# A change to a kernel

A Trainium2 kernel in raw Bass for eight cores. Each change is traced through the code before it is run; then its result is given, and at the end why.

## The inputs

From the reference program:

~~~python
kernel_name = 'mk_seq_postln_d1_jaxref_2048_a02b2d'
def setup_inputs(seed: int = 0):
    np.random.seed(seed)
    _w = jnp.asarray
    def _L0_attn_setup():
        import jax, jax.numpy as jnp
        import numpy as np
        B, S, D, H = (4, 2048, 2048, 16)
        DH = D // H
        key = jax.random.key(seed)
        ks = jax.random.split(key, 11)
        p = 0.02
        return {'x': jax.random.normal(ks[0], (B, S, D), jnp.float32), 'Wq': jax.random.normal(ks[1], (D, D), jnp.float32) * p, 'bq': jax.random.normal(ks[2], (D,), jnp.float32) * p, 'Wk': jax.random.normal(ks[3], (D, D), jnp.float32) * p, 'bk': jax.random.normal(ks[4], (D,), jnp.float32) * p, 'Wv': jax.random.normal(ks[5], (D, D), jnp.float32) * p, 'bv': jax.random.normal(ks[6], (D,), jnp.float32) * p, 'Wo': jax.random.normal(ks[7], (D, D), jnp.float32) * p, 'bo': jax.random.normal(ks[8], (D,), jnp.float32) * p, 'spiral_weight': jax.random.normal(ks[9], (H,), jnp.float32), 'helix_rotation': jax.random.normal(ks[10], (D,), jnp.float32)}
    _L0_attn_in = _L0_attn_setup()
    def _L0_ffn_setup():
        import jax, jax.numpy as jnp
        import numpy as np
        L, N, E, H, K = (2048, 8, 2048, 8192, 8)
        key = jax.random.key(seed)
        ks = jax.random.split(key, 6)
        return {'x': jax.random.normal(ks[0], (L, N, E), dtype=jnp.float32), 'proj1': jax.random.normal(ks[1], (H, E), dtype=jnp.float32) * 0.02, 'proj1_bias': jax.random.normal(ks[2], (H,), dtype=jnp.float32) * 0.02, 'proj2': jax.random.normal(ks[3], (E, H), dtype=jnp.float32) * 0.02, 'proj2_bias': jax.random.normal(ks[4], (E,), dtype=jnp.float32) * 0.02, 'gate_w': jax.random.normal(ks[5], (E, K), dtype=jnp.float32)}
    _L0_ffn_in = _L0_ffn_setup()
    _d = {
        "L0_attn_x": _L0_attn_in["x"],
        "L0_attn_Wq": _L0_attn_in["Wq"],
        "L0_attn_bq": _L0_attn_in["bq"],
        "L0_attn_Wk": _L0_attn_in["Wk"],
        "L0_attn_bk": _L0_attn_in["bk"],
        "L0_attn_Wv": _L0_attn_in["Wv"],
        "L0_attn_bv": _L0_attn_in["bv"],
        "L0_attn_Wo": _L0_attn_in["Wo"],
        "L0_attn_bo": _L0_attn_in["bo"],
        "L0_attn_spiral_weight": _L0_attn_in["spiral_weight"],
        "L0_attn_helix_rotation": _L0_attn_in["helix_rotation"],
        "L0_ffn_proj1": _L0_ffn_in["proj1"],
        "L0_ffn_proj1_bias": _L0_ffn_in["proj1_bias"],
        "L0_ffn_proj2": _L0_ffn_in["proj2"],
        "L0_ffn_proj2_bias": _L0_ffn_in["proj2_bias"],
        "L0_ffn_gate_w": _L0_ffn_in["gate_w"],
    }
    _x0 = _d["L0_attn_x"]
    _d["L0_attn_x"] = jax.random.normal(jax.random.fold_in(jax.random.key(seed), 1), (4, 2048, 2048), dtype=_x0.dtype)
    del _x0
    return _d
~~~

## The kernel

This version passes the check below. Parts that the changes do not touch are left out, as marked.

~~~python
import contextlib
import math
import numpy as np
import concourse.bass as bass
import concourse.mybir as mybir
from concourse.bass_utils import run_bass_kernel_spmd
F32 = mybir.dt.float32
BF16 = mybir.dt.bfloat16
AF = mybir.ActivationFunctionType
ALU = mybir.AluOpType
AX = mybir.AxisListType
PI = math.pi
# ... lines 13 to 21 left out
ROUNDS = []
# ... lines 23 to 48 left out
    return sum(is_h(x) for x in range(r))
# ... lines 50 to 52 left out
BANK_OF = {1: 0, 6: 0, 4: 1, 2: 1, 3: 2, 5: 2, 7: 3}
R_OFF = [16384, 18432, 10240, 12288, 6144, 8192, 0, 2048]
V_SEQ = ([(0, b) for b in range(8)] + [(1, b) for b in range(8)]
         + [(0, b) for b in range(8, 16)] + [(1, b) for b in range(8, 16)]
         + [(c, b) for c in (2, 3) for b in range(16)])
# ... lines 58 to 83 stand in the diff
    return (18 * h - (h > 0) - (h == 15) + tc + (h > 0 and tc > 2)
            + (h < 14 and tc > norm_step(h)))
def build():
# ... lines 87 to 93 stand in the diff
    wu = nc.dram_tensor("wu", [64, 128, 4096], F32, kind="ExternalInput").ap()
    bvr = nc.dram_tensor("bvr", [1, 2048], F32, kind="ExternalInput").ap()
    bor = nc.dram_tensor("bor", [1, 2048], F32, kind="ExternalInput").ap()
    b2r = nc.dram_tensor("b2r", [1, 2048], F32, kind="ExternalInput").ap()
    b1b = nc.dram_tensor("b1b", [128, 64], F32, kind="ExternalInput").ap()
# ... lines 99 to 104 stand in the diff
    with contextlib.ExitStack() as ctx:
        def sbuf(name, shape, dt, **kw):
            return ctx.enter_context(nc.sbuf_tensor(name, shape, dt, **kw))
        def sem(name):
            return ctx.enter_context(nc.semaphore(name))
        H = sbuf("H", [128, 65536], BF16)
        X = sbuf("X", [128, 16384], BF16)
        W = sbuf("W", [128, 12288], BF16)
        wslab = [W[:, i * 2048:(i + 1) * 2048] for i in range(6)]
        b2_bc = sbuf("b2_bc", [128, 2048], F32)
        bo_bc = sbuf("bo_bc", [128, 2048], F32)
        xpieces = sbuf("xpieces", [128, 1024], F32)
# ... lines 117 to 125 left out
        qbuf = [X[:, 4096 + i * 1024:5120 + i * 1024] for i in range(2)]
# ... lines 127 to 132 left out
        sq_q = X[:, 15360:16384]
        wk = [wslab[0], H[:, 63488:65536]]
        wv1 = [H[:, 55296 + i * 2048:57344 + i * 2048] for i in range(4)]
# ... lines 136 to 183 left out
        hid_s = [W[:, 7168:7680], W[:, 10752:11264], H[:, 44032:44544], H[:, 31744:32256],
                 H[:, 32256:32768]]
# ... lines 186 to 189 left out
            return {1: p[:, 1], 2: p[:, 0], 3: hid(q)[:, 3], 4: hid(q)[:, 0], 5: hid_s[q % 5],
                    6: hid(q)[:, 2], 7: hid(q)[:, 1]}[m]
# ... lines 192 to 197 stand in the diff
            x = res(s).rearrange("p (e h c) -> p e h c", h=2, c=256)
            return (x[:, :, 0], x[:, :, 1]) if s < 4 else (x[:, :, 1], x[:, :, 0])
# ... lines 200 to 207 left out
        sinv = sbuf("sinv", [128, 16], F32)
        cosv = sbuf("cosv", [128, 16], F32)
        qsc = sbuf("qsc", [128, 16], F32)
        bqs = sbuf("bqs", [128, 16], F32)
        bks = sbuf("bks", [128, 16], F32)
# ... lines 213 to 215 left out
        ident_sb = sbuf("ident_sb", [128, 128], BF16)
        xpiece = [xpieces[:, i * 512:(i + 1) * 512] for i in range(2)]
        kbuf = [kbuf2[i % 2] for i in range(15)] + [xpieces[:].bitcast(BF16)]
# ... lines 219 to 226 left out
        ps = ctx.enter_context(nc.psum_tensor("ps", [128, 4096], F32))
        bank = [ps[:, i * 512:(i + 1) * 512] for i in range(8)]
# ... lines 229 to 233 left out
        def fbank(r, i, n=1):
            o = (4 * (r % 2) + i) * 512
            return ps[:, o:o + 512 * n]
# ... lines 237 to 244 left out
        def x1_t(s, i):
            return X[:].rearrange("p (i c) -> p i c", c=1024)[:, 8 * i:8 * i + 8, half(s, 128)]
        def outer(r):
            o = 2048 * (r % 2)
            return ps[:, o:o + 2048].rearrange("p (b c) -> p b c", b=4)[:, 0:4:3]
        s_bias, s_late = sem("s_bias"), sem("s_late")
        s_bo = sem("s_bo")
        s_bv = [sem("s_bv0"), sem("s_bv1")]
# ... lines 253 to 263 stand in the diff
        s_wo = [sem(f"s_wo{i}") for i in range(16)]
        s_xb = [sem(f"s_xb{i}") for i in range(3)]
# ... lines 266 to 272 stand in the diff
        pe_wo = sem("pe_wo")
        pe_m4, pe_m3, pe_m2 = sem("pe_m4"), sem("pe_m3"), sem("pe_m2")
# ... lines 275 to 281 stand in the diff
        a_s4, a_u, a_c, a_h = sem("a_s4"), sem("a_u"), sem("a_c"), sem("a_h")
        a_early = sem("a_early")
        a_sd2, a_out = sem("a_sd2"), sem("a_out")
        d_trig, d_const, d_v = sem("d_trig"), sem("d_const"), sem("d_v")
# ... lines 286 to 298 left out
        def x_t(c, i):
            return H[:, c * 8192 + i * 512:c * 8192 + (i + 1) * 512]
# ... lines 301 to 303 left out
        def half(i, n=1024):
            return slice(i * n, (i + 1) * n)
        block = ctx.enter_context(nc.Block())
        @block.sync
        def _(e):
            e.dma_start(out=consts_sb[:], in_=consts[:]).then_inc(s_bias, 16)
            def load_bv(c):
                e.dma_start(out=bv_bc[c % 2],
                            in_=bvr[:, half(c, 512)].to_broadcast([128, 512]),
                            ).then_inc(s_bv[c % 2], 16)
# ... lines 314 to 321 stand in the diff
                if i == 5:
                    e.wait_ge(d_v, 24)
                    load_bv(2)
                if i == 20:
                    e.wait_ge(d_v, 32)
# ... lines 327 to 336 left out
                                in_=xpiece[(i - 1) % 2]).then_inc(s_xbo[(i - 1) % 2], 16)
# ... lines 338 to 344 stand in the diff
                            in_=xbo_scr[s * 128:(s + 1) * 128, :]).then_inc(s_xb[s], 16)
            e.wait_ge(d_norm, 16)
            e.dma_start(out=b2v, in_=b2r.to_broadcast([128, 2048])).then_inc(s_b2, 16)
# ... lines 348 to 366 left out
            def store(s, c0, c1):
                e.dma_start(out=out[s * 128:(s + 1) * 128, c0:c1],
                            in_=res(s)[:, c0:c1]).then_inc(s_out, 16)
# ... lines 370 to 378 left out
        def _(e):
            def load(dst, src, done):
                e.dma_start(out=dst, in_=src, max_dma_last_dim=8192).then_inc(done, 16)
            for g in range(4):
                if g == 1:
                    e.wait_ge(s_x[4], 16)
                load(H[:, half(g, 2048)], xtc[g], s_x[g])
                if g == 1:
                    e.wait_ge(s_wv1[0], 16)
                load(wslab[2 + g], wvc[g], s_wv[g])
                if g == 0:
                    e.wait_ge(s_x[0], 16)
                load(H[:, half(4 + g, 2048)], xtc[4 + g], s_x[4 + g])
# ... lines 392 to 403 stand in the diff
                    e.dma_start(out=rec_scr[:], in_=rec4[0:128:32, :]).then_inc(s_rst, 16)
# ... lines 405 to 421 stand in the diff
                        load(wslab[2 + g], wvc[8 + g], s_wv[g])
                if h == 9:
                    e.wait_ge(pe_v, 48)
                    for g in range(4):
                        load(wslab[2 + g], wvc[12 + g], s_wv[g])
                if h == 12:
                    e.wait_ge(pe_av, 192)
                    for d in range(4):
                        load(wo_sb[d], won[d], s_wo[d])
                if h == 13:
                    e.wait_ge(pe_v, 64)
# ... lines 433 to 442 stand in the diff
                if n == 62:
                    load(w62[0], wu[n, :, 0:3072], s_w[4])
                    load(w62[1], wu[n, :, 3072:4096], s_w[4])
                else:
                    load(X[:, 0:4096] if n == 63 else w_raw[slot(n)], wu[n], s_w[slot(n)])
# ... lines 448 to 450 left out
            e.wait_ge(d_v, 64)
# ... lines 452 to 468 left out
        def _(t):
# ... lines 470 to 478 stand in the diff
                                w[:, half(i % 4, 512)],
# ... lines 480 to 486 stand in the diff
                for c in range(4):
                    ins = t.matmul(dst[32 * c:32 * c + 32, 512:768],
                                   ones_sq_sb[:, 0:32], sq_q[:, half(c, 256)],
                                   start=True, stop=True)
                ins.then_inc(pe_nsum, 1)
# ... lines 492 to 495 left out
            t.wait_ge(s_x[0], 16)
            for _ in range(6):
                t.matmul(bank[7], H[:, half(0, 128)], H[:, half(0, 512)], start=True, stop=True)
            for g in range(4):
                for a in range(16):
                    c, blk = V_SEQ[a]
                    if a == 0:
                        t.wait_ge(s_x[g], 16)
                        t.wait_ge(s_wv[g], 16)
                    if a == 4:
                        t.wait_ge(s_x[4 + g], 16)
                    if a == 8:
                        t.wait_ge(s_wv1[g], 16)
                    if g == 3 and a >= 8:
                        t.wait_ge(d_v, a - 7)
                    elif g > 0 or a >= 8:
                        t.wait_ge(d_part, 16 * g + a - 7)
                    for i in range(4 * g, 4 * g + 4):
                        ins = v_mm(c, blk, i, a % 8, 4 * g, 4 * g + 4)
# ... lines 515 to 555 stand in the diff
                j, i = divmod(u, 16)
                kind, hd, c = job(h, j)
                b = JOB_BANK[job(h, j)]
# ... lines 559 to 588 stand in the diff
            def fill(h, u0, u1):
                for u in range(u0, u1):
                    filler(h, u)
            def p_v(n):
# ... lines 593 to 596 left out
                if h % 4 == 0 and tc in (0, 12, 13, 14, 15):
                    t.wait_ge(d_v, V_POS[h // 4, max(11, tc)] + 1)
                for sc in range(2):
                    ins = t.matmul(bank[4 + sc], v_blk(h // 4, tc)[:, half(h % 4, 128)],
                                   pbuf[n % 3][:, half(sc, 512)],
                                   start=(tc == 0), stop=(tc == 15))
                ins.then_inc(pe_av, 1)
            def denom(h, dst):
                t.wait_ge(d_hl, h + 1)
                if h < 13:
                    for part in range(2):
                        for c in range(4):
                            ins = t.matmul(dst[32 * c:32 * c + 32, 0:256], ones_sq_sb[:, 0:32],
                                           hl[:, half(4 * part + c, 256)],
                                           start=(part == 0), stop=(part == 1))
                    ins.then_inc(pe_den, 1)
                    return
                for sc in range(2):
                    for part in range(2):
                        ins = t.matmul(dst[:, half(sc, 512)], ones_sq_sb[:],
                                       hl[:, half(2 * part + sc, 512)],
                                       start=(part == 0), stop=(part == 1))
                ins.then_inc(pe_den, 1)
# ... lines 620 to 622 left out
            def wo_mm(s, d, c):
                ins = t.matmul(bank[s * 4 + c], pool_a[d][:, half(s, 128)],
                               wo_sb[d][:, half(c, 512)], start=(d == 0), stop=(d == 15))
                if d == 15:
                    ins.then_inc(pe_wo, 1)
            def wo_fill(d):
                wo_ready(d)
# ... lines 630 to 637 stand in the diff
                    if n == 1:
                        t.wait_ge(d_nprod, 1)
                    elif tc == 3 and h > 0:
                        t.wait_ge(a_exp, n)
                    elif tc == 4 and h > 0:
                        t.wait_ge(a_den, h)
                    elif tc == norm_step(h) + 1 and h < 14:
# ... lines 645 to 649 left out
                    for sc in range(2):
                        ins = t.matmul(pair[k % 2][:, half(sc, 512)],
# ... lines 652 to 654 left out
                    ins.then_inc(pe_sc, 1)
# ... lines 656 to 826 left out
            def group(g, k0, k1):
                s, e = GROUPS[g]
                for k in range(k0, k1):
                    h = hid(28 + k // 2)[:, ((3, 1) if s < 4 else (2, 0))[k % 2]]
                    ins = t.matmul(end_bank(g), h[:, half(s % 4, 128)], tile_of(60 + e, k),
# ... lines 832 to 852 left out
        def _(a):
            a.wait_ge(d_trig, 1)
            a.activation(out=sinv[:], in_=w_sb[:], func=AF.Sin)
            a.drain()
# ... lines 857 to 885 stand in the diff
                    a.wait_ge(d_norm, h)
                a.activation(out=avraw if h < 15 else avraw15, in_=ps_av, func=AF.Copy).then_inc(a_av, 1)
            def denom_out(h, src):
                a.wait_ge(pe_den, h + 1)
                if h < 13:
                    a.activation(out=rec4[:], in_=src[:, 0:256], func=AF.Copy).then_inc(a_den, 1)
                else:
# ... lines 893 to 904 stand in the diff
            for h in range(16):
                for tc in range(16):
# ... lines 907 to 912 left out
                    a.wait_ge(pe_sc, n + 1)
                    a.activation(out=pbuf[n % 3], in_=pair[turn(h, tc) % 2], func=AF.Exp,
                                 bias=neg_b[:, h:h + 1]).then_inc(a_exp, 1)
# ... lines 916 to 919 left out
                    for j in range(jobs(h)):
                        kind, hd, c = job(h, j)
                        if job_ends(h, j) == tc and kind == "k":
                            if (hd, c) == (15, 0):
# ... lines 924 to 942 stand in the diff
                a.wait_ge(d_x1bf, s + 1)
                a.activation(out=xb[s % 3], in_=xb[s % 3], func=AF.Identity,
                             scale=ln_rs[s][:], bias=ln_nm[s][:]).then_inc(a_x1, 1)
            def deviation(s):
                a.wait_ge(d_mv1, s + 1)
                a.activation(out=ln_sd[s][:], in_=ln_mv[s][:, 1:2], func=AF.Sqrt,
                             bias=eps_sb[:]).then_inc(a_sd1, 1)
            def turned_out(s, i):
                a.wait_ge(pe_xt, 2 * s + i + 1)
                a.activation(out=x1_t(s, i), in_=turned(s, i).rearrange("p (i c) -> p i c", c=128),
                             func=AF.Copy).then_inc(a_xt, 1)
# ... lines 954 to 963 left out
            def s4_copy(r):
# ... lines 965 to 967 left out
                a.activation(out=s4(r), in_=fbank(r, 1), func=AF.Copy).then_inc(a_s4, 1)
            def u_copy(r):
# ... lines 970 to 972 left out
                a.activation(out=fbank(r, 3), in_=fbank(r, 0), func=AF.Copy).then_inc(a_u, 1)
# ... lines 974 to 979 left out
            def c_copy(r):
# ... lines 981 to 983 left out
                if r < 2:
                    a.activation(out=sc_buf[r][:, 512:1024], in_=fbank(r, 2),
                                 func=AF.Copy).then_inc(a_c, 1)
                else:
                    a.activation(out=sc_buf[r % 2], in_=fbank(r, 1, 2),
                                 func=AF.Copy).then_inc(a_c, 1)
            def bias(r, k):
# ... lines 991 to 993 left out
            def gelu_second(r):
# ... lines 995 to 997 left out
                if r < 2:
                    a.activation(out=h[:, 0], in_=fbank(r, 0), func=AF.Gelu,
                                 bias=bias(r, 1)).then_inc(a_h, 1)
                else:
                    a.activation(out=h[:, 0:2], in_=fbank(r, 0, 2), func=AF.Gelu,
                                 bias=bias(r, 1)).then_inc(a_h, 1)
            def gelu_first(r):
                a.activation(out=hid(n_h(r))[:, 2:4], in_=fbank(r, 2, 2), func=AF.Gelu,
                             bias=bias(r, 0)).then_inc(a_h, 1)
# ... lines 1007 to 1011 left out
            for r in range(2):
                a.wait_ge(pe_m2, r + 1)
                a.activation(out=sc_buf[r][:, 0:512], in_=fbank(r, 1), func=AF.Copy)
                a.activation(out=hid(r)[:, 1], in_=fbank(r, 1), func=AF.Gelu,
                             bias=bias(r, 1)).then_inc(a_early, 1)
# ... lines 1017 to 1050 left out
        def _(v):
# ... lines 1052 to 1057 left out
            v.drain()
            v.scalar_tensor_tensor(t_b[:], t_a[:], -2 * PI, helix_sb,
                                   ALU.mult, ALU.add)
            v.drain()
            v.tensor_single_scalar(t_a[:], t_b[:], -PI, ALU.is_lt)
            v.drain()
            v.scalar_tensor_tensor(w_sb[:], t_a[:], 2 * PI, t_b[:], ALU.mult, ALU.add)
            v.drain()
            v.tensor_single_scalar(t_b[:], w_sb[:], PI / 2, ALU.add)
            v.drain()
            v.tensor_single_scalar(t_a[:], t_b[:], PI, ALU.is_gt)
            v.drain()
            v.scalar_tensor_tensor(cw_sb[:], t_a[:], -2 * PI, t_b[:],
                                   ALU.mult, ALU.add).then_inc(d_trig, 1)
            v.wait_ge(a_trig, 1)
            v.scalar_tensor_tensor(qsc[:], cosv[:], RSQRT_DH, spiral_bc,
                                   ALU.mult, ALU.mult)
            v.drain()
            v.tensor_mul(bqs[:], bq2_sb, qsc[:])
            v.drain()
            v.tensor_mul(bks[:], bk2_sb, sinv[:]).then_inc(d_const, 1)
            def v_out(c, blk, b):
                v.wait_ge(pe_v, V_POS[c, blk] + 1)
# ... lines 1081 to 1083 left out
                v.tensor_add(v_blk(c, blk), bank[b], bv_bc[c % 2]).then_inc(d_v, 1)
            def norm_pick(h, src):
# ... lines 1086 to 1088 left out
                v.drain()
# ... lines 1090 to 1092 left out
            def norm_out(h, src):
# ... lines 1094 to 1096 left out
                v.drain()
# ... lines 1098 to 1105 left out
            def normalise(h):
# ... lines 1107 to 1109 left out
                v.drain()
                v.tensor_mul(pool_a[h], avraw if h < 15 else avraw15,
                             rec if h < 15 else rec15).then_inc(d_norm, 1)
            def add_bo(i):
                v.wait_ge(s_xp[i % 2], 16 * (i // 2 + 1))
                v.tensor_add(xpiece[i % 2], xpiece[i % 2],
                             bo_bc[:, half(i % 4, 512)]).then_inc(d_xbo, 1)
            for g in range(4):
                v.drain()
                for a in range(16):
# ... lines 1120 to 1122 left out
                    else:
                        v.wait_ge(pe_v, a + 1)
                    if g == 0 and a % 8 == 0:
                        v.wait_ge(s_bv[c], 16)
                    if g < 3:
                        v.tensor_add(part[a], bank[a % 8],
# ... lines 1129 to 1134 stand in the diff
                    norm_pick(0, pair[1])
            norm_out(0, pair[1])
            for h in range(16):
                for tc in range(16):
# ... lines 1139 to 1143 left out
                    if tc == 1:
                        v.wait_ge(a_exp, n + 1)
                        v.drain()
                        v.tensor_add(acc, pbuf[(n - 1) % 3], pbuf[n % 3]).then_inc(d_acc, 2)
                    if tc > 1:
                        v.wait_ge(a_exp, n + 1)
                        v.drain()
# ... lines 1151 to 1162 left out
                    for j in range(jobs(h)):
                        kind, c, blk = job(h, j)
                        if job_ends(h, j) == tc and kind == "v":
                            v_out(c, blk, JOB_BANK[kind, c, blk])
                    if tc == 15:
                        v.drain()
                        v.tensor_copy(hl[:, half(0)], acc)
                        v.drain()
# ... lines 1171 to 1185 left out
            def unit_sums_c(n):
                b = raw(n).rearrange("p (a b) c -> p a b c", b=2)
                k = 0 if UNITS[n][0] == "h" else 1
                v.drain()
                v.tensor_sub(b[:, :, k], b[:, :, k], b[:, :, 1 - k]).then_inc(d_w, 1)
            for s in range(8):
# ... lines 1192 to 1200 left out
                for c in range(4):
# ... lines 1202 to 1204 left out
                    v.drain()
                    v.bn_stats(ln_st[s][:, c * 6:(c + 1) * 6], xb[s % 3][:, half(c, 512)])
                v.drain()
# ... lines 1208 to 1272 left out
            for r in range(NR):
# ... lines 1274 to 1307 left out
                if r in JOINS:
                    v.drain()
# ... lines 1310 to 1315 left out
            v.drain()
            def scales(s):
                v.wait_ge(a_sd2, s + 1)
                v.reciprocal(ln_rs[s][:], ln_sd[s][:])
                v.drain()
                v.scalar_tensor_tensor(ln_nm[s][:], ln_mv[s][:, 0:1], -1.0, ln_rs[s][:],
                                       ALU.mult, ALU.mult).then_inc(d_nm2, 1)
            for i, (g, n) in enumerate(ADDS):
# ... lines 1324 to 1339 left out
                if e + n == 4:
                    v.drain()
                    v.bn_aggr(ln_mv[s][:], ln_st[s]).then_inc(d_mv2, 1)
            scales(7)
            v.drain()
# ... lines 1345 to 1347 left out
def stage_inputs(L0_attn_x, L0_attn_Wq, L0_attn_bq, L0_attn_Wk, L0_attn_bk,
# ... lines 1349 to 1363 left out
    for n, (kind, c, j) in enumerate(UNITS):
# ... lines 1365 to 1372 left out
    def slabs(W, oc, ec):
        A = np.asarray(W, f).T
        return np.ascontiguousarray(
            A.reshape(ec, 128, oc, 128).transpose(2, 1, 0, 3)
        ).reshape(oc, 128, ec * 128)
    def chunks(A):
        return np.ascontiguousarray(
            A.reshape(4, 4, 128, 4, 512).transpose(3, 0, 2, 1, 4)
        ).reshape(16, 128, 2048)
    pick4 = np.zeros((128, 4), f)
    for n in range(4):
# ... lines 1384 to 1395 stand in the diff
        "bvr": np.asarray(L0_attn_bv, f).reshape(1, 2048),
        "bor": np.asarray(L0_attn_bo, f).reshape(1, 2048),
        "b2r": np.asarray(L0_ffn_proj2_bias, f).reshape(1, 2048),
        "b1b": np.ascontiguousarray(
            np.asarray(L0_ffn_proj1_bias, f).reshape(64, 128).T),
        "consts": consts,
        "ident": np.eye(128, dtype=f),
# ... lines 1403 to 1406 left out
        b, half = divmod(c, 2)
# ... lines 1408 to 1421 left out
        b, half = divmod(c, 2)
        out[b, half * 1024:(half + 1) * 1024, :] = res.results[c]["out"]
    return out
~~~

## The check

Each version is built for the chip and then run in the instruction-level simulator with its race detector on. The run must end, and the outputs must be finite and agree with the reference within bounds. A version can fail by a data race, a semaphore race, a deadlock, NaN or inf, wrong values, a read of memory that it has not written, or a refusal by the build. The simulator fills memory that was never written with NaN and refuses most reads of bytes that still belong to an earlier tile.

## Change 1, to the kernel above

~~~diff
--- before.py
+++ after.py
@@ -58,26 +58,29 @@
 V_POS = {cb: n for n, cb in enumerate(V_SEQ)}
 V_JOBS = [4, 3, 3, 2, 3, 3, 3, 3, 4, 4, 4, 4, 4, 0, 0, 0]
 def jobs(h):
-    return 6 + V_JOBS[h] if h < 13 else 7 if h == 13 else 5 if h == 14 else 0
+    return 2 + V_JOBS[h] if h < 13 else 4 if h < 15 else 0
 def job(h, j):
-    if h == 13 and j == 6:
-        return "k", 15, 0
-    if h == 14:
-        return ("k", 15, j + 1) if j < 3 else ("q", 15, j - 3)
-    if j < 4:
+    if h >= 13:
         return "k", h + 1, j
-    if j < 6:
-        return "q", h + 1, j - 4
-    return ("v",) + V_SEQ[20 + sum(V_JOBS[:h]) + j - 6]
+    if j < 2:
+        return "k", h + 1, 2 + j
+    return ("v",) + V_SEQ[20 + sum(V_JOBS[:h]) + j - 2]
+def rate(h):
+    return jobs(h) if h < 13 else 6 if h == 13 else 7
 def job_ends(h, j):
-    if h < 13:
-        return (16 * j + 15) // jobs(h)
-    return (16 * j + 15) // 8 if j < 6 else 15
+    return (16 * j + 15) // rate(h)
 def begun(h, tc):
-    n = jobs(h) * tc if h < 13 else 8 * tc if h == 14 or tc < 12 else 48 + 4 * tc
-    return min(n, 16 * jobs(h))
+    return min(rate(h) * tc, 16 * jobs(h))
 JOBS = [(h, j) for h in range(16) for j in range(jobs(h))]
 JOB_BANK = {job(h, j): 6 + n % 2 for n, (h, j) in enumerate(JOBS)}
+K_SEQ = [(0, 2), (0, 3)] + [job(h, j)[1:] for h, j in JOBS if job(h, j)[0] == "k"]
+K_POS = {hc: n for n, hc in enumerate(K_SEQ)}
+PAIRS = [("q", 2 * (u // 2)) if u % 2 == 0 else ("k", 2 * (u // 2)) for u in range(15)]
+NU = len(PAIRS)
+def k_own_loaded(h):
+    return h < 14
+def k_done(h):
+    return K_POS[h, 3] + 1
 def norm_step(h):
     return 13 if h in (3, 13) else 12
 def turn(h, tc):
@@ -87,7 +90,7 @@
     nc = bass.Bass("TRN2", target_bir_lowering=False)
     xtc = nc.dram_tensor("xtc", [16, 128, 2048], F32, kind="ExternalInput").ap()
     xn = nc.dram_tensor("xn", [1024, 2048], F32, kind="ExternalInput").ap()
-    wqt = nc.dram_tensor("wqt", [16, 128, 2048], F32, kind="ExternalInput").ap()
+    wqk = nc.dram_tensor("wqk", [15, 128, 4096], F32, kind="ExternalInput").ap()
     wkt = nc.dram_tensor("wkt", [16, 128, 2048], F32, kind="ExternalInput").ap()
     wvc = nc.dram_tensor("wvc", [16, 128, 2048], F32, kind="ExternalInput").ap()
     won = nc.dram_tensor("won", [16, 128, 2048], F32, kind="ExternalInput").ap()
@@ -99,6 +102,7 @@
     consts = nc.dram_tensor("consts", [128, 68], F32, kind="ExternalInput").ap()
     xbo_scr = nc.dram_tensor("xbo_scr", [1024, 2048], F32, kind="Internal").ap()
     x1_scr = nc.dram_tensor("x1_scr", [1024, 2048], F32, kind="Internal").ap()
+    qk_scr = nc.dram_tensor("qk_scr", [15, 128, 2048], BF16, kind="Internal").ap()
     rec_scr = nc.dram_tensor("rec_scr", [4, 256], F32, kind="Internal").ap()
     ident = nc.dram_tensor("ident", [128, 128], F32, kind="ExternalInput").ap()
     out = nc.dram_tensor("out", [1024, 2048], F32, kind="ExternalOutput").ap()
@@ -192,6 +196,23 @@
         s4_buf = [H[:, 57344 + i * 1024:58368 + i * 1024].bitcast(F32) for i in range(2)]
         s4_third = H[:, 63488:64512].bitcast(F32)
         sc_buf = [H[:, 59392 + i * 2048:61440 + i * 2048].bitcast(F32) for i in range(2)]
+        own_side = {1: X[:, 8192:12288], 3: H[:, 49152:53248], 4: X[:, 0:4096],
+                    6: X[:, 4096:8192], 7: X[:, 12288:16384],
+                    2: H[:, 8192:12288], 5: H[:, 4096:8192]}
+        own11, own21 = H[:, 8192:12288], H[:, 12288:16384]
+        own12, own22 = H[:, 0:4096], H[:, 4096:8192]
+        own_raw = [H[:, 45056:49152], H[:, 36864:40960], bo_bc[:].bitcast(BF16)]
+        own_pair = [xpieces[:].bitcast(BF16), b2_bc[:, 0:1024].bitcast(BF16)]
+        own_one = [H[:, 53248:54272], H[:, 54272:55296]]
+        own_out = [wslab[1], H[:, 63488:65536]]
+        def own_blocks(u):
+            return own_raw[u % 3].rearrange("p (b c) -> p b c", b=4)
+        def own_pairs(u):
+            return own_pair[u % 2].rearrange("p (b c) -> p b c", b=2)
+        def own_weights(u, m):
+            return {1: own_pairs(u)[:, 1], 2: own_pairs(u)[:, 0], 3: own_blocks(u)[:, 3],
+                    4: own_blocks(u)[:, 1], 5: own_one[u % 2], 6: own_blocks(u)[:, 2],
+                    7: own_blocks(u)[:, 0]}[m]
         def s4(r):
             return s4_third if r == 2 else s4_buf[r % 2]
         def own_halves(s):
@@ -253,11 +274,19 @@
         s_b2 = sem("s_b2")
         s_rst, s_rec = sem("s_rst"), sem("s_rec")
         s_id = sem("s_id")
-        s_x = [sem(f"s_x{i}") for i in range(16)]
+        s_x = [sem(f"s_x{i}") for i in range(8)]
+        s_xo = sem("s_xo")
         s_xp = [sem("s_xp0"), sem("s_xp1")]
         s_xbo = [sem("s_xbo0"), sem("s_xbo1")]
         s_wk = [sem("s_wk0"), sem("s_wk1")]
-        s_wq = sem("s_wq")
+        s_own = [sem(f"s_own{i}") for i in range(3)]
+        s_qk = [sem("s_qk0"), sem("s_qk1")]
+        s_kl, s_ql = [sem("s_kl0"), sem("s_kl1")], [sem("s_ql0"), sem("s_ql1")]
+        pe_o4, pe_o3, pe_o1, pe_o2 = sem("pe_o4"), sem("pe_o3"), sem("pe_o1"), sem("pe_o2")
+        pe_o5, pe_o7 = sem("pe_o5"), sem("pe_o7")
+        a_o4, a_o0, a_oc, a_own = sem("a_o4"), sem("a_o0"), sem("a_oc"), sem("a_own")
+        d_ox, d_ow, d_ot, d_of = sem("d_ox"), sem("d_ow"), sem("d_ot"), sem("d_of")
+        g_ox = sem("g_ox")
         s_wv = [sem(f"s_wv{i}") for i in range(4)]
         s_wv1 = [sem(f"s_wv1{i}") for i in range(4)]
         s_w = [sem(f"s_w{i}") for i in range(6)]
@@ -266,7 +295,7 @@
         s_x1w = [sem(f"s_x1w{i}") for i in range(3)]
         s_res = [sem(f"s_res{i}") for i in range(6)]
         s_out = sem("s_out")
-        pe_k, pe_q, pe_v = sem("pe_k"), sem("pe_q"), sem("pe_v")
+        pe_k, pe_v = sem("pe_k"), sem("pe_v")
         pe_part, d_part = sem("pe_part"), sem("d_part")
         pe_nsum, pe_nall = sem("pe_nsum"), sem("pe_nall")
         pe_sc, pe_av, pe_den = sem("pe_sc"), sem("pe_av"), sem("pe_den")
@@ -275,7 +304,7 @@
         pe_end = sem("pe_end")
         pe_xt = sem("pe_xt")
         pe_m1, pe_m5, pe_m7 = sem("pe_m1"), sem("pe_m5"), sem("pe_m7")
-        a_trig, a_k, a_q = sem("a_trig"), sem("a_k"), sem("a_q")
+        a_trig, a_k = sem("a_trig"), sem("a_k")
         a_ksq, a_qsq, a_exp = sem("a_ksq"), sem("a_qsq"), sem("a_exp")
         a_av, a_den = sem("a_av"), sem("a_den")
         a_sd1, a_x1 = sem("a_sd1"), sem("a_x1")
@@ -314,8 +343,11 @@
             e.wait_ge(s_wv[0], 16)
             load_bv(0)
             load_bv(1)
-            e.wait_ge(d_v, 18)
             e.dma_start(out=b1_sb[:], in_=b1b[:]).then_inc(s_late, 16)
+            for u in range(NU):
+                e.wait_ge(a_own, 2 * u + 2)
+                e.dma_start(out=qk_scr[u], in_=own_out[u % 2]).then_inc(s_qk[u % 2], 16)
+            e.wait_ge(pe_o7, NU)
             e.dma_start(out=bo_bc[:], in_=bor.to_broadcast([128, 2048]),
                         ).then_inc(s_bo, 16)
             for i in range(33):
@@ -338,7 +370,7 @@
             e.wait_ge(s_xbo[0], 256)
             e.wait_ge(s_xbo[1], 256)
             e.wait_ge(pe_v, 64)
-            e.wait_ge(pe_q, 32)
+            e.wait_ge(pe_k, len(K_SEQ))
             e.wait_ge(pe_sc, 248)
             for s in range(3):
                 e.dma_start(out=xb[s],
@@ -392,12 +424,39 @@
                 if g == 0:
                     e.wait_ge(s_wv[0], 16)
                 load(wv1[g], wvc[4 + g], s_wv1[g])
+            for u in range(3):
+                load(own_raw[u], wqk[u], s_own[u])
             load(wk[0], wkt[0], s_wk[0])
-            load(wslab[1], wqt[0], s_wq)
+            load(ident_sb[:], ident, s_id)
             for i in range(8, 16):
-                load(H[:, half(i, 2048)], xtc[i], s_x[i])
+                load(H[:, half(i, 2048)], xtc[i], s_xo)
+            for i in range(4):
+                e.wait_ge(s_x[i], 16)
+            e.tensor_tensor(own_side[3], own12, own22, ALU.subtract).then_inc(g_ox, 1)
+            for i in range(4, 8):
+                e.wait_ge(s_x[i], 16)
+            e.wait_ge(d_v, 4)
+            e.tensor_tensor(own_side[4], own21, own11, ALU.subtract).then_inc(g_ox, 1)
+            for u in range(3, NU):
+                e.wait_ge(pe_o7, u - 2)
+                load(own_raw[u % 3], wqk[u], s_own[u % 3])
+            def load_heads(h):
+                if k_own_loaded(h):
+                    e.dma_start(out=kbuf[h][:, 0:1024],
+                                in_=qk_scr[h // 2 * 2 + 1, :, half(1 - h % 2)],
+                                ).then_inc(s_kl[h % 2], 16)
+                e.dma_start(out=qbuf[h % 2], in_=qk_scr[h // 2 * 2, :, half(1 - h % 2)],
+                            ).then_inc(s_ql[h % 2], 16)
+            e.wait_ge(pe_o7, NU)
+            e.wait_ge(s_qk[0], 112)
+            e.wait_ge(s_qk[1], 96)
+            load_heads(0)
+            e.wait_ge(s_qk[1], 112)
             load(wk[1], wkt[1], s_wk[1])
-            load(ident_sb[:], ident, s_id)
+            e.wait_ge(d_of, NU)
+            for g in range(1, 4):
+                load(wv1[g], wvc[4 + g], s_wv1[g])
+            e.wait_ge(s_qk[0], 128)
             for h in range(16):
                 if 2 <= h < 15:
                     e.wait_ge(d_rec, h - 1)
@@ -405,17 +464,18 @@
                     e.wait_ge(s_rst, 16 * (h - 1))
                     e.dma_start(out=rec, in_=rec_scr.rearrange("a b -> (a b)").unsqueeze(0)
                                 .to_broadcast([128, 1024])).then_inc(s_rec, 16)
-                if h < 15:
-                    if h < 14:
-                        e.wait_ge(pe_k, 4 * (h + 1))
-                        load(wk[h % 2], wkt[h + 2], s_wk[h % 2])
-                    e.wait_ge(pe_q, 2 * (h + 1))
-                    load(wslab[1], wqt[h + 1], s_wq)
+                if h < 14:
+                    e.wait_ge(pe_k, k_done(h))
+                    load(wk[h % 2], wkt[h + 2], s_wk[h % 2])
                 e.wait_ge(d_nprod, h + 1)
                 e.tensor_tensor(nroot[:], nprod[:], half_sb[:], ALU.pow).then_inc(g_root, 1)
                 e.wait_ge(g_root, h + 1)
                 e.tensor_single_scalar(neg_b[:, h:h + 1], nroot[:], -1.0,
                                        ALU.mult).then_inc(g_negb, 1)
+                if h < 15:
+                    if h > 0:
+                        e.wait_ge(pe_sc, 16 * h)
+                    load_heads(h + 1)
                 if h == 1:
                     e.wait_ge(pe_v, 24)
                     for g in range(4):
@@ -433,10 +493,9 @@
                     for d in range(4, 8):
                         load(wo_sb[d], won[d], s_wo[d])
                 if h == 14:
-                    e.wait_ge(pe_k, 64)
+                    e.wait_ge(pe_k, len(K_SEQ))
                     for d in range(8, 14):
                         load(wo_sb[d], won[d], s_wo[d])
-            e.wait_ge(pe_q, 32)
             for d in range(14, 16):
                 load(wo_sb[d], won[d], s_wo[d])
             def load_unit(n):
@@ -470,9 +529,6 @@
             def k_mm(h, c, i, b):
                 return t.matmul(bank[b], wk[h % 2][:, half(i, 128)], x_t(c, i),
                                 start=(i == 0), stop=(i == 15))
-            def q_mm(c, i, b):
-                return t.matmul(bank[b], wslab[1][:, half(i, 128)], x_t(c, i),
-                                start=(i == 0), stop=(i == 15))
             def v_mm(c, blk, i, b, i0=0, i1=16):
                 w = wv1[i // 4] if c == 1 else wslab[2 + i // 4]
                 return t.matmul(bank[b], x_t(blk // 4, i)[:, half(blk % 4, 128)],
@@ -480,7 +536,7 @@
                                 start=(i == i0), stop=(i == i1 - 1))
             def norm_sums(h, dst):
                 t.wait_ge(a_ksq, 2 * (h + 1))
-                t.wait_ge(a_qsq, 2 * (h + 1))
+                t.wait_ge(a_qsq, h + 1)
                 for c in range(4):
                     t.matmul(dst[32 * c:32 * c + 32, 0:512], ones_sq_sb[:, 0:32],
                              hl[:, half(c, 512)], start=True, stop=True)
@@ -515,41 +571,85 @@
                     ins.then_inc(pe_v if g == 3 else pe_part, 1)
             def k_job(c, b):
                 for i in range(16):
-                    if i % 4 == 0:
-                        t.wait_ge(s_x[4 * c + i // 4], 16)
                     ins = k_mm(0, c, i, b)
                 ins.then_inc(pe_k, 1)
-            def q_job(c, b):
-                for i in range(16):
-                    ins = q_mm(c, i, b)
-                ins.then_inc(pe_q, 1)
             def v_job(blk, b, i0=0, i1=16):
                 for i in range(i0, i1):
                     ins = v_mm(0, blk, i, b)
                 if i1 == 16:
                     ins.then_inc(pe_v, 1)
+            def own_product(u, m):
+                w = own_weights(u, m)
+                for i in range(8):
+                    ins = t.matmul(fbank(u, BANK_OF[m]), w[:, half(i, 128)],
+                                   own_side[m][:, half(i, 512)],
+                                   start=m in (3, 4) and i == 0, stop=True,
+                                   skip_group_check=True)
+                return ins
+            def own4(u):
+                if u < 2:
+                    t.wait_ge(g_ox, 2)
+                    t.wait_ge(d_v, 10 + 4 * u)
+                else:
+                    t.wait_ge(a_own, 2 * u - 3)
+                t.wait_ge(s_own[u % 3], 16 * (u // 3 + 1))
+                own_product(u, 4).then_inc(pe_o4, 1)
+            def own3(u):
+                if u < 2:
+                    t.wait_ge(d_v, 11 + 4 * u)
+                else:
+                    t.wait_ge(a_own, 2 * u - 2)
+                own_product(u, 3).then_inc(pe_o3, 1)
+            def own2(u):
+                t.wait_ge(d_ow, u + 1)
+                t.wait_ge(a_o4, u + 1)
+                own_product(u, 2).then_inc(pe_o2, 1)
+            def own1(u):
+                if u == 0:
+                    t.wait_ge(d_ox, 1)
+                t.wait_ge(d_ot, u + 1)
+                own_product(u, 1).then_inc(pe_o1, 1)
+            def own5(u):
+                own_product(u, 5).then_inc(pe_o5, 1)
+            def own67(u):
+                t.wait_ge(a_o0, u + 1)
+                if u == 0:
+                    t.wait_ge(d_ox, 2)
+                own_product(u, 6)
+                if u == 0:
+                    t.wait_ge(d_ox, 3)
+                own_product(u, 7).then_inc(pe_o7, 1)
+            own4(0)
+            own4(1)
+            own3(0)
+            own3(1)
+            own2(0)
+            own2(1)
+            own1(0)
+            own5(0)
+            own67(0)
+            own1(1)
+            own5(1)
+            for u in range(2, NU):
+                own67(u - 1)
+                own4(u)
+                own3(u)
+                own2(u)
+                own1(u)
+                own5(u)
+            own67(NU - 1)
+            t.wait_ge(s_xo, 128)
+            t.wait_ge(a_own, 2 * NU - 2)
+            v_job(8, 4)
+            v_job(9, 5)
             t.wait_ge(s_wk[0], 16)
-            t.wait_ge(d_v, 9)
-            k_job(0, 0)
-            t.wait_ge(d_v, 10)
-            k_job(1, 1)
-            t.wait_ge(s_wq, 16)
-            t.wait_ge(d_v, 11)
-            q_job(0, 2)
-            t.wait_ge(d_v, 12)
-            q_job(1, 3)
-            t.wait_ge(d_v, 15)
             k_job(2, 6)
-            t.wait_ge(d_v, 13)
-            v_job(8, 4)
-            t.wait_ge(d_v, 14)
-            v_job(9, 5)
+            k_job(3, 7)
             t.wait_ge(d_v, 17)
             v_job(10, 4)
-            t.wait_ge(d_v, 16)
-            k_job(3, 7)
             t.wait_ge(d_v, 18)
             v_job(11, 5, 0, 11)
+            t.wait_ge(a_own, 2 * NU)
             norm_sums(0, pair[1])
             v_job(11, 5, 11, 16)
             def filler(h, u):
@@ -559,30 +659,24 @@
                 if i == 0:
                     n = JOBS.index((h, j))
                     if n < 2:
-                        t.wait_ge(a_k, 3 + n)
+                        t.wait_ge(a_k, 1 + n)
                     else:
                         kind2, hd2, c2 = job(*JOBS[n - 2])
                         if kind2 == "k":
-                            t.wait_ge(a_k, 4 * hd2 + c2 + 1)
-                        elif kind2 == "q":
-                            t.wait_ge(a_q, 2 * hd2 + c2 + 1)
+                            t.wait_ge(a_k, K_POS[hd2, c2] + 1)
                         else:
                             t.wait_ge(d_v, V_POS[hd2, c2] + 1)
                 if kind == "k":
-                    if c == 0 and i == 0:
+                    if i == 0:
                         t.wait_ge(s_wk[hd % 2], 16 * (hd // 2 + 1))
                     ins = k_mm(hd, c, i, b)
                     if i == 15:
                         ins.then_inc(pe_k, 1)
-                elif kind == "q":
-                    if c == 0 and i == 0:
-                        t.wait_ge(s_wq, 16 * (hd + 1))
-                    ins = q_mm(c, i, b)
-                    if i == 15:
-                        ins.then_inc(pe_q, 1)
                 else:
                     if hd >= 2 and c == 0 and i % 4 == 0:
                         t.wait_ge(s_wv[i // 4], 16 * hd)
+                    if hd == 1 and c == 8 and i in (4, 8, 12):
+                        t.wait_ge(s_wv1[i // 4], 32)
                     ins = v_mm(hd, c, i, b)
                     if i == 15:
                         ins.then_inc(pe_v, 1)
@@ -630,8 +724,10 @@
                 for c in (2, 3):
                     wo_mm(1, d, c)
             for h in range(16):
-                t.wait_ge(a_k, 4 * (h + 1))
-                t.wait_ge(a_q, 2 * (h + 1))
+                t.wait_ge(a_k, k_done(h))
+                if k_own_loaded(h):
+                    t.wait_ge(s_kl[h % 2], 16 * (h // 2 + 1))
+                t.wait_ge(s_ql[h % 2], 16 * (h // 2 + 1))
                 for tc in range(16):
                     n = 16 * h + tc
                     k = turn(h, tc)
@@ -857,29 +953,46 @@
             a.activation(out=cosv[:], in_=cw_sb[:], func=AF.Sin).then_inc(a_trig, 1)
             a.activation(out=warm[:], in_=eps_sb[:], func=AF.Exp)
             a.wait_ge(d_const, 1)
+            def own4_copy(u):
+                a.wait_ge(pe_o4, u + 1)
+                if u >= 2:
+                    a.wait_ge(d_ot, u - 1)
+                a.activation(out=s4_buf[u % 2], in_=fbank(u, 1), func=AF.Copy).then_inc(a_o4, 1)
+            def own0_copy(u):
+                a.wait_ge(pe_o1, u + 1)
+                a.activation(out=fbank(u, 3), in_=fbank(u, 0), func=AF.Copy).then_inc(a_o0, 1)
+            def own_inner(u):
+                a.wait_ge(pe_o5, u + 1)
+                if u >= 2:
+                    a.wait_ge(d_of, u - 1)
+                a.activation(out=sc_buf[u % 2], in_=fbank(u, 1, 2), func=AF.Copy).then_inc(a_oc, 1)
+            def own_pair_out(u, k):
+                kind, h = PAIRS[u]
+                h += 1 - k
+                a.wait_ge(d_of, u + 1)
+                if k == 0 and u >= 2:
+                    a.wait_ge(s_qk[u % 2], 16 * (u // 2))
+                sc, b = (qsc, bqs) if kind == "q" else (sinv, bks)
+                a.activation(out=own_out[u % 2][:, half(k)], in_=fbank(u, 2 * k, 2),
+                             func=AF.Identity, scale=sc[:, h:h + 1],
+                             bias=b[:, h:h + 1]).then_inc(a_own, 1)
             def k_out(h, c):
-                a.wait_ge(pe_k, 4 * h + c + 1)
+                a.wait_ge(pe_k, K_POS[h, c] + 1)
                 a.activation(out=kbuf[h][:, half(c, 512)], in_=k_from(h, c),
                              func=AF.Identity, scale=sinv[:, h:h + 1],
                              bias=bks[:, h:h + 1]).then_inc(a_k, 1)
-            def q_out(h, c):
-                a.wait_ge(pe_q, 2 * h + c + 1)
-                a.activation(out=qbuf[h % 2][:, half(c, 512)], in_=q_from(h, c),
-                             func=AF.Identity, scale=qsc[:, h:h + 1],
-                             bias=bqs[:, h:h + 1]).then_inc(a_q, 1)
             def k_from(h, c):
-                return bank[(0, 1, 6, 7)[c] if h == 0 else JOB_BANK["k", h, c]]
-            def q_from(h, c):
-                return bank[2 + c if h == 0 else JOB_BANK["q", h, c]]
+                return bank[4 + c if h == 0 else JOB_BANK["k", h, c]]
             def k_square(h, i):
-                a.wait_ge(a_k, 4 * h + 2 * i + 2)
+                if i == 0 and k_own_loaded(h):
+                    a.wait_ge(s_kl[h % 2], 16 * (h // 2 + 1))
+                else:
+                    a.wait_ge(a_k, K_POS[h, 2 * i + 1] + 1)
                 a.activation(out=hl[:, half(i)], in_=kbuf[h][:, half(i)],
                              func=AF.Square).then_inc(a_ksq, 1)
-            def q_square(h, c0, c1):
-                a.wait_ge(a_q, 2 * h + c1)
-                a.activation(out=sq_q[:, c0 * 512:c1 * 512],
-                             in_=qbuf[h % 2][:, c0 * 512:c1 * 512],
-                             func=AF.Square).then_inc(a_qsq, c1 - c0)
+            def q_square(h):
+                a.wait_ge(s_ql[h % 2], 16 * (h // 2 + 1))
+                a.activation(out=sq_q, in_=qbuf[h % 2], func=AF.Square).then_inc(a_qsq, 1)
             def p_v_out(h):
                 a.wait_ge(pe_av, 16 * (h + 1))
                 if 0 < h < 15:
@@ -893,12 +1006,24 @@
                     a.activation(out=rec if h < 15 else rec15, in_=src,
                                  func=AF.Copy).then_inc(a_den, 1)
             a.wait_ge(d_v, 16)
-            k_out(0, 0)
-            k_out(0, 1)
+            own4_copy(0)
+            own4_copy(1)
+            own0_copy(0)
+            own_inner(0)
+            own_pair_out(0, 0)
+            own0_copy(1)
+            own_pair_out(0, 1)
+            own_inner(1)
+            for u in range(2, NU):
+                own_pair_out(u - 1, 0)
+                own4_copy(u)
+                own_pair_out(u - 1, 1)
+                own0_copy(u)
+                own_inner(u)
+            own_pair_out(NU - 1, 0)
+            own_pair_out(NU - 1, 1)
             k_square(0, 0)
-            q_out(0, 0)
-            q_out(0, 1)
-            q_square(0, 0, 2)
+            q_square(0)
             k_out(0, 2)
             k_out(0, 3)
             k_square(0, 1)
@@ -924,19 +1049,13 @@
                                 a.wait_ge(s_xbo[0], 256)
                                 a.wait_ge(s_xbo[1], 256)
                             k_out(hd, c)
-                        if job_ends(h, j) == tc and kind == "q":
-                            q_out(hd, c)
                     if h < 15:
-                        if tc == (7, 6, 4)[max(h - 12, 0)]:
+                        if tc == (7, 6, 5)[max(h - 12, 0)]:
                             k_square(h + 1, 0)
-                        if tc == (8, 8, 6)[max(h - 12, 0)]:
+                        if tc == (8, 11, 10)[max(h - 12, 0)]:
                             k_square(h + 1, 1)
-                        if h < 13 and h != 3 and tc == 10:
-                            q_square(h + 1, 0, 2)
-                        if (h in (3, 13) and tc == 10) or (h == 14 and tc == 8):
-                            q_square(h + 1, 0, 1)
-                        if (h in (3, 13) and tc == 11) or (h == 14 and tc == 10):
-                            q_square(h + 1, 1, 2)
+                        if tc == (10 if h < 13 else 8):
+                            q_square(h + 1)
             p_v_out(15)
             denom_out(15, pair[0])
             def normalise_first(s):
@@ -1129,6 +1248,42 @@
                                      bv_bc[c] if g == 0 else part[a]).then_inc(d_part, 1)
                     else:
                         v.tensor_add(v_blk(c, blk), bank[a % 8], part[a]).then_inc(d_v, 1)
+            def own_sums(u):
+                b = own_blocks(u)
+                v.wait_ge(s_own[u % 3], 16 * (u // 3 + 1))
+                if u >= 2:
+                    v.wait_ge(pe_o5, u - 1)
+                v.tensor_add(own_pairs(u), b[:, 2:4], b[:, 1:2].to_broadcast([128, 2, 1024]))
+                v.tensor_add(own_one[u % 2], b[:, 3], b[:, 0])
+                v.drain()
+                b = own_raw[u % 3].rearrange("p (a b c) -> p a b c", a=2, b=2)
+                v.tensor_sub(b[:, :, 0], b[:, :, 0], b[:, :, 1]).then_inc(d_ow, 1)
+            def own_short(u):
+                v.wait_ge(pe_o3, u + 1)
+                v.wait_ge(a_o4, u + 1)
+                if u >= 2:
+                    v.wait_ge(a_own, 2 * u - 2)
+                v.tensor_add(fbank(u, 0), fbank(u, 2), s4_buf[u % 2]).then_inc(d_ot, 1)
+            def own_finish(u):
+                v.wait_ge(pe_o7, u + 1)
+                v.wait_ge(a_oc, u + 1)
+                v.tensor_sub(outer(u), outer(u), sc_buf[u % 2].rearrange(
+                    "p (b c) -> p b c", b=2)).then_inc(d_of, 1)
+            for i in range(8):
+                v.wait_ge(s_x[i], 16)
+            own_sums(0)
+            v.tensor_add(own_side[1], own11, own22).then_inc(d_ox, 1)
+            own_short(0)
+            own_sums(1)
+            own_short(1)
+            v.tensor_add(own_side[6], own12, own11).then_inc(d_ox, 1)
+            v.tensor_add(own_side[7], own21, own22).then_inc(d_ox, 1)
+            own_finish(0)
+            for u in range(2, NU):
+                own_sums(u)
+                own_finish(u - 1)
+                own_short(u)
+            own_finish(NU - 1)
             for blk in range(8, 12):
                 v_out(0, blk, 4 + blk % 2)
                 if blk == 10:
@@ -1384,12 +1539,17 @@
         pick4[32 * n, n] = 1
     def by_head(a):
         return np.asarray(a, f).reshape(16, 128).T
+    by_slab = {"q": slabs(L0_attn_Wq, 16, 16), "k": slabs(L0_attn_Wk, 16, 16)}
+    def head_pair(kind, h):
+        a, b = by_slab[kind][h], by_slab[kind][h + 1]
+        return np.concatenate([a[:, 1024:], b[:, 1024:], b[:, :1024], a[:, :1024]], axis=1)
+    wqk = np.stack([head_pair(kind, h) for kind, h in PAIRS])
     consts = np.concatenate(
         [by_head(L0_attn_helix_rotation), by_head(L0_attn_bq), by_head(L0_attn_bk),
          np.tile(np.asarray(L0_attn_spiral_weight, f), (128, 1)), pick4], axis=1)
     shared = {
-        "wqt": slabs(L0_attn_Wq, 16, 16),
-        "wkt": slabs(L0_attn_Wk, 16, 16),
+        "wqk": wqk,
+        "wkt": by_slab["k"],
         "wvc": chunks(np.asarray(L0_attn_Wv, f).T),
         "won": np.ascontiguousarray(np.asarray(L0_attn_Wo, f).T).reshape(16, 128, 2048),
         "wu": wu.reshape(64, 128, 4096),
~~~

### Trace

1. Hunks in order.
 - `jobs`, `job`, `rate`, `job_ends`, `begun`: fillers for heads 0–12 become two K chunks (2, 3) plus V. Heads 13 and 14 get four K jobs each.
 - `K_SEQ`, `PAIRS`, `NU` = 15: new counting for `pe_k`/`a_k`.
 - DRAM: `wqt` becomes `wqk`; `qk_scr` is added.
 - Views `own_*` over X, H, xpieces, b2_bc, bo_bc and wslab[1].
 - New semaphores; `s_x` shrinks to 8, `s_xo` collects eight loads.
 - Sync: 15 stores, and the bo load after `pe_o7`. The `d_v` 18 wait goes.
 - GpSimd: two subtracts, `wqk` loads, `load_heads`, wv1 reload.
 - PE: a seven-product phase, shortened start, new filler waits.
 - ACT: copies and `own_pair_out`. DVE: `own_sums`, `own_short`, `own_finish`.
 - Host: `head_pair`.

2. Algebra. `head_pair` gives blocks 0..3 = a2, b2, b1, a1 (1 = i 0–7, 2 = i 8–15). Sums: pairs[0] = b1+b2, pairs[1] = a1+b2, `own_one` = a1+a2. The subtract leaves block 0 = a2−b2 and block 2 = b1−a1. The sides are B11+B22, B11, B12−B22, B21−B11, B22, B11+B12, B21+B22, with column 1 being chunk c=1. These are the seven Strassen products.
 Bank 1 holds M4, is copied, then gains M2. Bank 2 holds M3, then M5. Bank 0 = M3+M4 written by DVE, then M1; it is copied to bank 3; M6 goes to bank 0 and M7 to bank 3. `outer` minus banks 1, 2 gives bank 0 = M1+M3+M6−M2 and bank 3 = M1+M4+M7−M5. Correct.
 Banks 0, 1 are head b for c=0, 1; banks 2, 3 are head a. `h += 1 - k` with `fbank(u, 2 * k, 2)` and the read `half(1 - h % 2)` agree.

3. Do matmuls with `start` false add onto DVE and ACT data? The Trainium skill says these engines leave the written bits alone and a matmul without the flag adds where the bit is set. Banks 0, 3, 4, 7 were fully written by the V groups, and `start=m in (3, 4) and i == 0` clears only banks 1, 2, 5, 6. Bits on 0, 3, 4, 7 remain set for all 15 trips.

4. PSUM reuse, first trips. `own4(0)` waits `d_v` 10: bank 1's last V is a=9, the tenth increment. `own4(1)` waits 14 for bank 5 (a=13). `own3` waits 11 and 15 for a=10 and a=14. Bank 0 is first written by DVE after its own V reads; bank 3 by ACT after `a.wait_ge(d_v, 16)`.
 Middle, u=2: `own4` waits `a_own` 1, which is `own_pair_out(0, 0)`, the reader of banks 0, 1. `own3` waits 2, the reader of banks 2, 3. Increments come in the order (0,0),(0,1),(1,0), so 2u−3 and 2u−2 are exact. `own_short(2)` waits `a_own` 2 before writing bank 0.
 Inside a trip: M2 follows `a_o4`; M1 follows `d_ot`, which also covers the bank 2 read before M5; M6 and M7 follow `a_o0`; `own_finish` follows `pe_o7` and `a_oc`. No two engines share a bank unordered.
 Last: u=14 is in banks 0–3; `v_job(8, 4)` waits `a_own` 28, freeing banks 4–7. `norm_sums` waits 30.

5. SBUF reuse in the phase. `own_sums(u)` overwrites pair and one buffers after `pe_o5` u−1, the last reader at u−2. `own_raw` reload u waits `pe_o7` u−2, which is `own67(u-3)`. The in-place subtract writes only blocks 0 and 2, after a drain, while PE reads blocks 3 and 1 for M3 and M4. `s4_buf` reuse waits `d_ot` u−1; `sc_buf` waits `d_of` u−1. All hold.

6. Does the phase deadlock? PE: 4(0),4(1),3(0),3(1),2(0),2(1). `own2(1)` needs `d_ow` 2; DVE reaches it after `own_short(0)`, which needs `pe_o3` 1 and `a_o4` 1, both earlier. `own67(0)` needs `d_ox` 3, behind `own_short(1)`, which needs `pe_o3` 2 and `a_o4` 2. ACT's `own_pair_out(0, 0)` needs `d_of` 1, from `pe_o7` 1 and `a_oc` 1. At u=2, PE does `own67(1)` first; DVE finishes 1; ACT outputs (1,0) and then copies M4 of u=2. No cycle.

7. Stores and loads through `qk_scr`. Could two stores on one `s_qk` mix partial counts? `own_pair_out(u, 0)` waits `16 * (u // 2)`, so store u−2 lands before store u is issued. Even u: eight stores, 128; odd: seven, 112. `load_heads(0)` waits 112 and 96, past stores 0 and 1; later loads follow 128 and 112. `s_ql` gets 8 loads per parity and `s_kl` 7; the waits `16 * (h // 2 + 1)` match. Each next load follows `pe_sc` 16h, so the old kbuf and qbuf readers are done. Head 1's load has no such wait, but that part of X is behind `pe_o7` 15; the place of kbuf2 is left out.

8. Aliases. own_side[7] and own_side[6] cover sq_q and qbuf; `q_square(0)` waits `s_ql`, issued after `pe_o7` 15. wk[1] overlays own_out[1]; its load waits `s_qk[1]` 112. wv1[1..3] overlay s4_buf and sc_buf; the reload waits `d_of` 15, and filler (1, 8) waits `s_wv1` 32. wv1[0] is untouched below 57344. bo_bc is reloaded after `pe_o7` 15.
 Early writes to own_raw, own_side[3] and X[0:4096] depend on `part`, `v_blk` and kbuf2, whose lines are left out. `d_v` 4 before own_side[4] suits `part` laid over X at 1024 columns each, but that is not printed.

9. Steady state. K_SEQ has 2+26+8 = 36 entries. Head 13: rate 6, ends 2, 5, 7, 10; squares at 6 and 11. Head 14: rate 7, ends 2, 4, 6, 9; squares at 5 and 10. Both precede norm steps 13 and 12. For heads 0–12 the slowest case, rate 4, ends K at 3 and 7, squared at 8. V sums to 44, reaching 24 after head 0, 32 after head 3, 48 after head 8 and 64 after head 12, as `pe_v` 24, 48, 64 and `V_POS` need.
 Filler bank waits: n=0, 1 on banks 6, 7 wait `a_k` 1, 2, the outputs of K(0,2), K(0,3). GpSimd's new `pe_sc` 16h wait needs only head h−1, so `neg_b` for h+1 is not starved.
 The removed `pe_q` 32 before wo_sb[14:16] is replaced by `pe_k` 36 at h=14.

10. Operands: GpSimd touches SBUF only; DVE takes one PSUM input each in `own_short` and `own_finish`; DMAs from `qk_scr` are bf16 to bf16; widths 4096, 2048 and 1024 fit their views. bf16 block sums add error of rounding size to q and k, which are rounded to bf16 anyway.

11. Forecast: no printed line breaks. The riskiest new access is DVE's `own_short` writing bank 0 under later accumulating matmuls, closed by `t.wait_ge(d_ot, u + 1)` and by the bits staying set. What is left is early aliasing in the lines left out, and the bounds on values. A pass is expected.

Verdict before the run: it passes the check (chance of passing: 82 in 100).

### Result

The version passed the check.

## Why change 1 passed

A near version deadlocked:

~~~text
DeadlockException: Deadlock detected!
simulate(): machine quiescent with 5 timeline(s) still parked — deadlock:
  Core 0: PE waits for DVE, DVE waits for PL, PL waits for PE.
  Core 0: PE is stuck at I-2526 (EventSemaphore, just before kernel.py:550): d_nsel (Sem228) is 2 and must be >= 3. DVE I-14861 (TensorScalarPtr, kernel.py:1210) would add 1, but comes 8 instructions after I-14853, where DVE is stuck; 13 more instructions would add to it.
[cut]
~~~

From that version to this one:

~~~diff
--- before.py
+++ after.py
@@ -459,8 +459,4 @@
             e.wait_ge(s_qk[0], 128)
             for h in range(16):
-                if h < 15:
-                    if h > 0:
-                        e.wait_ge(pe_sc, 16 * h)
-                    load_heads(h + 1)
                 if 2 <= h < 15:
                     e.wait_ge(d_rec, h - 1)
@@ -477,4 +473,8 @@
                 e.tensor_single_scalar(neg_b[:, h:h + 1], nroot[:], -1.0,
                                        ALU.mult).then_inc(g_negb, 1)
+                if h < 15:
+                    if h > 0:
+                        e.wait_ge(pe_sc, 16 * h)
+                    load_heads(h + 1)
                 if h == 1:
                     e.wait_ge(pe_v, 24)
~~~

The easiest place to break was Pool's per-head loop, where the change adds `e.wait_ge(pe_sc, 16 * h)` before `load_heads(h + 1)`. The rule comes from the code: Pool runs its stream in order, so PE must be able to reach that count without anything Pool still owes.

In the near version the wait opened the iteration. At h = 2 it asks for `pe_sc` 32, all scores of heads 0 and 1. Behind it stood `e.wait_ge(d_rec, h - 1)`, the `rec_scr` transfer that raises `s_rec`, and the `neg_b` work.

The message has PE needing `d_nsel` 3 with 2 reached, DVE parked 8 instructions before the one that would raise it, and DVE waiting on Pool. That fits head 2's norm pick, made during head 1. DVE is likely parked in normalise(0) on `s_rec`; that wait is among lines left out. PE then never finishes head 1's scores and Pool never passes 32.

This version serves the reciprocal and `neg_b[:, h:h + 1]` first, then waits for `pe_sc` 16h, which needs scores only through head h−1. The prefetch still follows the last score read of `qbuf[(h + 1) % 2]`, by head h−1. The simulator pass settles nothing about the chip.

The trace in hindsight. The forecast was right. The nearest step was 9: "GpSimd's new `pe_sc` 16h wait needs only head h−1". That is true and it clears `neg_b`, but the step did not mention the reciprocal transfer and `s_rec`, likely the link that closed the near version's cycle. Step 6 tested only PE, ACT and DVE in the seven-product phase for a cycle.

Recounts agree: 36 K entries, 44 V jobs, `s_qk` totals 128 and 112.

Step 8 left the early writes to `own_raw`, `own_side[3]` and `X[0:4096]` open because their aliases are in left-out lines, and step 7 left the place of kbuf2 open. The pass settles both for the simulator only.

To carry over. When a wait for another engine's progress is added to an in-order queue that also serves that engine, list everything behind the wait, later iterations included, and check that the awaited count can be reached without any of it.
